# A change to a kernel

A Trainium2 kernel in raw Bass for eight cores. Each change is traced through the code before it is run; then its result is given, and at the end why.

## The inputs

From the reference program:

~~~python
kernel_name = 'mk_conv_seq_d2_conv_nchw192_9d1003'
~~~

The reference program's inputs, by name, type and shape, before any split over the cores:

~~~text
x: float32 [4, 192, 128, 128]
L0_conv_g1: float32 [192]
L0_conv_b1: float32 [192]
L0_conv_w_qkv: float32 [576, 192, 1, 1]
L0_conv_w_dw: float32 [576, 1, 3, 3]
L0_conv_temp: float32 [6, 1, 1]
L0_conv_w_head: float32 [6, 6, 3, 3]
L0_conv_w_proj: float32 [192, 192, 1, 1]
L0_conv_g2: float32 [192]
L0_conv_b2: float32 [192]
L0_conv_w_fc1: float32 [384, 192]
L0_conv_b_fc1: float32 [384]
L0_conv_w_fc2: float32 [192, 384]
L0_conv_b_fc2: float32 [192]
L0_conv_w_sa: float32 [1, 192, 3, 3]
L0_conv_b_sa: float32 [1]
L1_conv_ln_w: float32 [192]
L1_conv_ln_b: float32 [192]
L1_conv_in_proj_w: float32 [384, 192]
L1_conv_conv_w: float32 [192, 1, 3, 3]
L1_conv_conv_b: float32 [192]
L1_conv_x_proj_w: float32 [4, 20, 192]
L1_conv_dt_proj_w: float32 [4, 192, 12]
L1_conv_dt_proj_b: float32 [4, 192]
L1_conv_A_log: float32 [4, 192, 4]
L1_conv_Ds: float32 [4, 192]
L1_conv_out_norm_w: float32 [192]
L1_conv_out_norm_b: float32 [192]
L1_conv_out_proj_w: float32 [192, 192]
~~~

## The kernel

This version passes the check below. Parts that the changes do not touch are left out, as marked.

~~~python
import concourse.bass as bass
from concourse import mybir
from contextlib import ExitStack
import numpy as np
FP32 = mybir.dt.float32
BF16 = mybir.dt.bfloat16
FP32R = mybir.dt.float32r
ALU = mybir.AluOpType
ACT = mybir.ActivationFunctionType
AXX = mybir.AxisListType.X
B, C, HH, WW = 1, 192, 128, 128
CORES, IMAGES = 8, 4
L = HH * WW
P = 96
ROWS = 4
NPX = ROWS * WW
CHUNKS = HH // ROWS
HEADS, HD = 6, 32
HID = 384
TAPS = [(dy, dx) for dy in range(3) for dx in range(3)]
PLANE = (HH + 2) * (WW + 2)
LN_EPS = 1e-5
DMA = 16
# ... lines 24 to 29 left out
        self.pairs = b * (CHUNKS // 2) + self.half
# ... lines 31 to 33 left out
        self.is_first = known and self.s == 0
        self.is_real = not known or 0 <= self.s < CHUNKS
        self.is_last = known and self.s == CHUNKS
        self.is_convolved = self.is_real or self.is_last
    def back(self, k):
        return Chunk(self.b, self.j, self.i - k)
# ... lines 40 to 52 left out
def attention_statistics(nc, d):
    with ExitStack() as ctx:
        def sb(name, shape, dt=FP32):
            return ctx.enter_context(nc.sbuf_tensor("a_" + name, shape, dt))
        def ps(name, shape):
            return ctx.enter_context(nc.psum_tensor("a_" + name, shape, FP32))
# ... lines 59 to 61 left out
        def sem(name):
            sems.append(nc.alloc_semaphore("a_" + name))
            return sems[-1]
        PRODS = 6
        mean_w = sb("mean_w", [P, P])
        ones = sb("ones", [P, P])
        ident = sb("ident", [P, P])
# ... lines 69 to 75 stand in the diff
        head_mask = sb("head_mask", [P, 2, 3, C])
        head_conv = sb("head_conv", [P, 2, 3, C])
        consts = sb("consts", [P, 2])
        x_sum = sb("x_sum", [P, NPX])
        sq_sum = sb("sq_sum", [P, NPX])
# ... lines 81 to 95 stand in the diff
        qkt = sb("qkt", [128, ROWS, 2, 2, P])
        gs = sb("gs", [P, 2, HD])
# ... lines 98 to 100 left out
        nk = sb("nk", [P, 2, HD])
        nqs = sb("nqs", [P, 2])
        nks = sb("nks", [P, 2, HD])
        s_pad = sb("s_pad", [P, 2, HD + 2])
        mx = sb("mx", [P, 2])
        ex = sb("ex", [P, 2, HD])
        sm = sb("sm", [P, 2])
# ... lines 108 to 119 stand in the diff
        end_loaded = sem("end_loaded")
        v_prep = sem("v_prep")
# ... lines 122 to 124 left out
        v_stored = [sem(f"v_stored{p}") for p in range(2)]
        border_zero = sem("border_zero")
        square_seq = sem("square_seq")
        k_squared = sem("k_squared")
# ... lines 129 to 133 left out
        xc_ready = sem("xc_ready")
        sq_ready = sem("sq_ready")
# ... lines 136 to 142 stand in the diff
        zero_row_ready = sem("zero_row_ready")
        zeros_ready = sem("zeros_ready")
        carried = sem("carried")
        raw_ready = sem("raw_ready")
# ... lines 147 to 163 stand in the diff
        x1v = d["x1"].rearrange("b (h p) n -> b p h n", h=2)
        vv = d["v"].rearrange("b (h p) n -> b p h n", h=2)
# ... lines 166 to 168 left out
        def _(sp):
# ... lines 170 to 173 left out
            def store_x1(k):
                sp.wait_ge(x1_ready, k.q + 1)
                sp.dma_start(x1v[k.b, :, :, bass.ds(k.s * NPX, NPX)], x1[k.p][:]).then_inc(x1_stored[k.p], DMA)
            def store_v(k):
                sp.wait_ge(qkv_evac, k.q * 6 + 6)
                px = bass.ds((k.s * ROWS + 1) * WW, NPX)
                sp.dma_start(vv[k.b, :, :, px], v_raw[k.p][:]).then_inc(v_stored[k.p], DMA)
# ... lines 181 to 204 left out
            for dst, src in loads:
                sp.dma_start(dst[:], src).then_inc(w_loaded, DMA)
            for dst, src in end_loads:
                sp.dma_start(dst[:], src).then_inc(end_loaded, DMA)
            sp.wait_ge(zero_row_ready, 1)
            for row in (0, HH + 1):
                for h in range(2):
                    sp.dma_start(vv[0, :, h, row * WW:(row + 1) * WW], zeros[:]).then_inc(border_zero, DMA)
# ... lines 213 to 216 left out
            for p in range(2):
                sp.wait_ge(v_stored[p], DMA * B * CHUNKS // 2)
            sp.wait_ge(mt_stored, DMA * B)
        @block.gpsimd
        def _(pool):
# ... lines 222 to 231 left out
            last.then_inc(w_ready, 1)
            def clear(rows):
                z = zeros[:, None, None, :].to_broadcast(rows.shape)
                nc.gpsimd.tensor_tensor(rows, z, z, ALU.add).then_inc(zeros_ready, 1)
            def sum_x(k):
                pool.wait_ge(x_loaded[k.p], (k.pairs + 1) * DMA)
                pool.wait_ge(mu_ready, k.q)
                nc.gpsimd.tensor_tensor(x_sum[:], x_in[k.p][:, 0], x_in[k.p][:, 1], ALU.add).then_inc(x_summed, 1)
            def sum_squares(k):
                pool.wait_ge(sq_ready, k.q + 1)
                pool.wait_ge(var_ready, k.q)
                nc.gpsimd.tensor_tensor(sq_sum[:], sq[:, 0], sq[:, 1], ALU.add).then_inc(sq_summed, 1)
            def start(b):
                pool.wait_ge(zero_row_ready, 1)
                pool.wait_ge(img_done, b)
                clear(raw[0][:, :, 0:2, 1:WW + 1])
            def add(k, t):
# ... lines 249 to 265 stand in the diff
                if k.back(1).is_real:
                    sum_squares(k.back(1))
                if k.back(3).is_convolved:
                    for t in range(1, 9):
                        add(k.back(3), t)
# ... lines 271 to 312 stand in the diff
                mu = stat_ps[:].unsqueeze(1).broadcast_to([P, 2, NPX])
                nc.vector.tensor_tensor(xc[k.p][:], x_in[k.p][:], mu, ALU.subtract).then_inc(xc_ready, 1)
# ... lines 315 to 342 stand in the diff
                    nc.vector.tensor_tensor(head_w[:, :, 3 * dx:3 * dx + 3, :], head_w[:, :, 3 * dx:3 * dx + 3, :],
                                            head_mask[:], ALU.mult).then_inc(v_prep, 1)
                dve.wait_ge(v_prep, 3)
                hw = head_w[:].rearrange("p h (x y) c -> p h x y c", x=3)
                for h in range(2):
                    nc.vector.tensor_tensor(head_conv[:, h], hw[:, h, :, 0, :], hw[:, h, :, 1, :], ALU.add).then_inc(v_prep, 1)
                dve.wait_ge(v_prep, 5)
                for h in range(2):
                    last = nc.vector.tensor_tensor(head_conv[:, h], head_conv[:, h], hw[:, h, :, 2, :], ALU.add)
                last.then_inc(head_ready, 1)
            def end(b):
                prepare_head()
                n = [0]
                def link(ins):
                    n[0] += 1
                    ins.then_inc(fin_v, 1)
# ... lines 359 to 361 left out
                dve.wait_ge(gram_done, (b + 1) * (CHUNKS + 1))
                dve.wait_ge(k_squared, (b + 1) * (CHUNKS + 1))
# ... lines 364 to 400 left out
                for h in range(2):
                    for j in range(3):
                        r = slice(32 * j, 32 * j + 32)
                        last = nc.vector.tensor_scalar(attn_bd[r, h, r], ex[r, h], sm[r, h:h + 1], None, ALU.mult)
# ... lines 405 to 407 left out
                dve.wait_ge(mt_stored, b * DMA)
                nc.vector.tensor_copy(mt[:], mt_ps).then_inc(img_done, 1)
# ... lines 410 to 458 stand in the diff
                chunk, tap = divmod(k.c * PTAPS + t - PRODS, PTAPS)
# ... lines 460 to 472 stand in the diff
                        act.wait_ge(square_seq, k.c * 2 + h)
                    ins = nc.scalar.activation(k_squares[:, rows], kc[k.p][:, h, rows], ACT.Square,
                                               accum_out=k_sums[:, h, k.c:k.c + 1])
                    ins.then_inc(square_seq, 1)
# ... lines 477 to 518 stand in the diff
                nc.scalar.activation(nqs[:], nq[:], ACT.Sqrt, bias=consts[:, 1:2])
                nc.scalar.activation(nks[:], nk[:], ACT.Sqrt, bias=consts[:, 1:2]).then_inc(fin_s, 1)
                nc.scalar.preload_act_table_set("natural_log_exp_and_others")
                act.wait_ge(fin_v, b * FIN_V + 14)
                for h in range(2):
                    last = nc.scalar.activation(ex[:, h], conv_ps[:, h], ACT.Exp, bias=mx[:, h:h + 1],
                                                accum_out=sm[:, h:h + 1])
                last.then_inc(fin_s, 1)
            nc.scalar.preload_act_table_set("natural_log_exp_and_others")
# ... lines 528 to 580 stand in the diff
                nc.tensor.matmul(stat_ps[:], mean_w[:], sq_sum[:], start=True, stop=True).then_inc(var_ready, 1)
# ... lines 582 to 603 stand in the diff
                    last = nc.tensor.matmul(nk_ps[:, h], ones[:], dk[:, h], start=True, stop=True)
                last.then_inc(fin_t, 1)
# ... lines 606 to 608 left out
                for o in range(2):
                    for n, (h, dx) in enumerate((h, dx) for h in range(2) for dx in range(3)):
                        last = nc.tensor.matmul(conv_ps[:, o], head_conv[:, h, dx, o * P:(o + 1) * P],
                                                s_pad[:, h, dx:dx + HD], start=(n == 0), stop=(n == 5))
# ... lines 613 to 618 left out
def attention_and_mlp(nc, d):
    with ExitStack() as ctx:
        def sb(name, shape, dt=FP32):
            return ctx.enter_context(nc.sbuf_tensor("b_" + name, shape, dt))
        def ps(name, shape):
            return ctx.enter_context(nc.psum_tensor("b_" + name, shape, FP32))
# ... lines 625 to 627 left out
        def sem(name):
            sems.append(nc.alloc_semaphore("b_" + name))
            return sems[-1]
# ... lines 631 to 636 stand in the diff
        w2_high, w2_low = sb("w2_high", [128, 3, C], FP32R), sb("w2_low", [128, 3, C], FP32R)
        w2 = sb("w2", [128, 3, C])
        b2 = sb("b2", [P, 2])
        wsa = sb("wsa", [P, 2, 9])
        consts = sb("consts", [P, 2])
        zeros = sb("zeros", [9 * PLANE // 1300, 1300])
        mt = sb("mt", [P, 2, C])
        x1 = [sb(f"x1{p}", [P, 2, NPX]) for p in range(2)]
        wdw = sb("wdw", [P, 6, 9])
        raw = [sb(f"raw{p}", [P, 2, ROWS + 2, WW + 2]) for p in range(2)]
        prod = [sb(f"prod{i}", [P, ROWS, WW]) for i in range(PRODS)]
        v = [sb(f"v{p}", [P, 2, ROWS, WW]) for p in range(2)]
        x2 = [sb(f"x2{p}", [P, 2, NPX]) for p in range(2)]
# ... lines 650 to 654 left out
        rstd = sb("rstd", [P, 2, NPX])
# ... lines 656 to 661 left out
        o_ps = ps("o_ps", [P, 2, NPX])
        stat_ps = ps("stat_ps", [P, NPX])
# ... lines 664 to 666 left out
        w_loaded = sem("w_loaded")
        w_ready = sem("w_ready")
# ... lines 669 to 674 left out
        conv_seq = sem("conv_seq")
        prod_ready = sem("prod_ready")
        add_seq = sem("add_seq")
# ... lines 678 to 680 left out
        x2_ready = sem("x2_ready")
# ... lines 682 to 685 left out
        ln_done = sem("ln_done")
        r_ready = sem("r_ready")
        xr_done = sem("xr_done")
# ... lines 689 to 697 left out
        y_ready = sem("y_ready")
# ... lines 699 to 705 stand in the diff
        class Turn:
            def __init__(self, j, i, b=0):
                self.j, self.i, self.p, self.b = j, i, i % 2, b
                self.q = 2 * j + i
                self.pairs = j + i // 2
                known = isinstance(j, int)
                self.is_first = known and self.q == 0
                self.is_real = not known or 0 <= self.q < TOTAL
            def back(self, k):
                return Turn(self.j, self.i - k, self.b)
# ... lines 716 to 730 left out
        def _(sp):
            def load(b, s, p, waits=True):
                if waits:
                    sp.wait_ge(x2_ready, b * CHUNKS + s - 1)
                px = bass.ds(s * NPX, NPX)
                sp.dma_start(x1[p][:], x1v[b, :, :, px]).then_inc(xv_loaded[p], DMA)
# ... lines 737 to 740 left out
            def store_x2(b, s, p):
                sp.wait_ge(x2_ready, b * CHUNKS + s + 1)
                sp.dma_start(x2v[b, :, :, bass.ds(s * NPX, NPX)], x2[p][:]).then_inc(x2_stored[p], DMA)
# ... lines 744 to 795 left out
        def _(pool):
# ... lines 797 to 811 left out
            def add(k, t):
                pool.wait_ge(prod_ready, k.q * PTAPS + t + 1)
                if t == 1:
                    if k.q >= 2:
                        pool.wait_ge(o_ready, k.q - 1)
                    first = prod[(k.q * PTAPS) % PRODS][:]
                else:
                    pool.wait_ge(add_seq, k.q * PSUMS + t - 1)
                    first = v[k.p][:, 1]
                nc.gpsimd.tensor_tensor(v[k.p][:, 1], first, prod[(k.q * PTAPS + t) % PRODS][:], ALU.add).then_inc(add_seq, 1)
# ... lines 822 to 836 left out
        def _(dve):
            dve.wait_ge(w_loaded, DMA * len(loads))
            dve.wait_ge(w_ready, 1)
            nc.vector.tensor_copy(w1_high[:], w1[:])
            nc.vector.tensor_copy(w2_high[:], w2[:]).then_inc(w_high, 1)
            dve.wait_ge(w_high, 1)
            nc.vector.tensor_tensor(w1_low[:], w1[:], w1_high[:].bitcast(FP32), ALU.subtract)
            nc.vector.tensor_tensor(w2_low[:], w2[:], w2_high[:].bitcast(FP32), ALU.subtract).then_inc(w_split, 1)
            def center(k):
                dve.wait_ge(mu_ready, k.q + 1)
                dve.wait_ge(x2_ready, k.q + 1)
                dve.wait_ge(xg_ready, k.q)
                mu = stat_ps[:].unsqueeze(1).broadcast_to([P, 2, NPX])
                nc.vector.tensor_tensor(xn[k.p][:], x2[k.p][:], mu, ALU.subtract).then_inc(xc_ready, 1)
            def add_x1(k):
                dve.wait_ge(xv_loaded[k.p], (k.pairs + 1) * IN_DMAS * DMA)
                dve.wait_ge(o_ready, k.q + 1)
# ... lines 854 to 860 stand in the diff
                r = rstd[:, 1:2, :].broadcast_to([P, 2, NPX])
                nc.vector.tensor_tensor(xn[k.p][:], xn[k.p][:], r, ALU.mult).then_inc(xr_done, 1)
                dve.wait_ge(xr_done, k.q + 1)
                for h in range(2):
                    last = nc.vector.tensor_scalar(xg[k.p][:, h], xn[k.p][:, h], ln_gb[:, h, 0:1], ln_gb[:, h, 1:2],
                                                   ALU.mult, ALU.add)
# ... lines 867 to 885 left out
            def conv(k, lo, hi):
                if not k.is_real:
                    return
                for t in range(lo, hi):
                    dy, dx = TAPS[t]
                    window = raw[k.p][:, 0, dy:dy + ROWS, dx:dx + WW]
                    w = wdw[:, 4, t:t + 1]
                    if t == 0:
                        dve.wait_ge(xv_loaded[k.p], (k.pairs + 1) * IN_DMAS * DMA)
                        if k.q >= 2:
                            dve.wait_ge(o_ready, k.q - 1)
                        ins = nc.vector.tensor_scalar(v[k.p][:, 0], window, w, None, ALU.mult)
                    else:
                        dve.wait_ge(conv_seq, k.q * VTAPS + t)
                        ins = nc.vector.scalar_tensor_tensor(v[k.p][:, 0], window, w, v[k.p][:, 0], ALU.mult, ALU.add)
                    ins.then_inc(conv_seq, 1)
# ... lines 902 to 929 left out
        def _(act):
# ... lines 931 to 953 left out
            def products(k, lo, hi):
                if not k.is_real:
                    return
                for t in range(lo, hi):
                    if t == 0:
                        act.wait_ge(xv_loaded[k.p], (k.pairs + 1) * IN_DMAS * DMA)
                    chunk, tap = divmod(k.q * PTAPS + t - PRODS, PTAPS)
                    if chunk >= 0:
                        act.wait_ge(add_seq, chunk * PSUMS + max(tap, 1))
                    dy, dx = TAPS[t]
                    nc.scalar.activation(prod[(k.q * PTAPS + t) % PRODS][:], raw[k.p][:, 1, dy:dy + ROWS, dx:dx + WW],
                                         ACT.Identity, scale=wdw[:, 5, t:t + 1], bias=consts[:, 1:2]).then_inc(prod_ready, 1)
# ... lines 966 to 1054 left out
def gate_and_scan_inputs(nc, d):
    with ExitStack() as ctx:
        def sb(name, shape, dt=FP32):
            return ctx.enter_context(nc.sbuf_tensor("c_" + name, shape, dt))
        def ps(name, shape):
            return ctx.enter_context(nc.psum_tensor("c_" + name, shape, FP32))
# ... lines 1061 to 1063 left out
        def sem(name):
            sems.append(nc.alloc_semaphore("c_" + name))
            return sems[-1]
        mean_w = sb("mean_w", [P, P])
        ones = sb("ones", [P, P])
        ln_gb = sb("ln_gb", [P, 2, 2])
# ... lines 1070 to 1074 left out
        consts = sb("consts", [P, 2])
        b_half = sb("b_half", [P, 1])
        bias_in = sb("bias_in", [P, 4])
        x2 = [sb(f"x2{p}", [P, 2, NPX]) for p in range(2)]
# ... lines 1079 to 1087 left out
        prod = [sb(f"prod{p}", [P, 2, ROWS, WW]) for p in range(2)]
        rstd = sb("rstd", [P, 2, NPX])
        raw = [sb(f"raw{p}", [P, 2, ROWS + 2, WW + 2]) for p in range(2)]
# ... lines 1091 to 1101 left out
        w_loaded = sem("w_loaded")
        w_ready = sem("w_ready")
# ... lines 1104 to 1107 left out
        bias_ready = sem("bias_ready")
# ... lines 1109 to 1111 left out
        prod_ready = sem("prod_ready")
# ... lines 1113 to 1122 left out
        ln_done = sem("ln_done")
        r_ready = sem("r_ready")
# ... lines 1125 to 1130 left out
        carried = sem("carried")
        raw_ready = sem("raw_ready")
        conv_seq = sem("conv_seq")
# ... lines 1134 to 1138 left out
        VTAPS = 16
        loads = [(ln_gb, d["ln3_gb"]), (w_in, d["w_in"]), (cw, d["cw"]), (cb, d["cb"]), (w_x, d["w_x"]), (b_sa, d["b_sa"])]
# ... lines 1141 to 1144 left out
        def _(sp):
# ... lines 1146 to 1166 left out
            def store_u(k):
                lo, hi = 1 if k.is_first else 0, 1 if k.is_last else ROWS
# ... lines 1169 to 1270 left out
        def _(dve):
# ... lines 1272 to 1279 left out
            def conv(k, lo, hi):
                if lo == 0:
                    dve.wait_ge(raw_ready, k.c + 1)
                    dve.wait_ge(u_ready, k.c - 1) if not k.is_first else dve.wait_ge(u_ready, k.c)
                for i in range(lo, hi):
                    (dy, dx), h, t = TAPS[i // 2], i % 2, i // 2
                    window = raw[k.p][:, h, dy:dy + ROWS, dx:dx + WW]
                    w = cw[:, h, t:t + 1]
                    if t == 0:
                        ins = nc.vector.tensor_scalar(acc[k.p][:, h], window, w, None, ALU.mult)
                    else:
                        dve.wait_ge(conv_seq, k.c * VTAPS + i - 1)
                        ins = nc.vector.scalar_tensor_tensor(acc[k.p][:, h], window, w, acc[k.p][:, h], ALU.mult, ALU.add)
                    ins.then_inc(conv_seq, 1)
# ... lines 1294 to 1311 left out
            def step(k):
                now, older = k.back(1), k.back(3)
# ... lines 1314 to 1325 left out
        def _(act):
# ... lines 1327 to 1344 left out
            def rows_above(k):
                if k.is_first:
                    act.wait_ge(zeros_ready, k.b * 2 + 1)
                    return
                act.wait_ge(conv_seq, k.back(1).c * VTAPS)
                act.wait_ge(prod_ready, k.back(1).c)
                act.wait_ge(raw_ready, k.c)
                nc.scalar.copy(raw[k.p][:, :, 0:2, 1:WW + 1],
                               raw[1 - k.p][:, :, ROWS:ROWS + 2, 1:WW + 1]).then_inc(carried, 1)
                if k.is_last:
                    act.wait_ge(zeros_ready, k.b * 2 + 2)
                    act.wait_ge(carried, (k.b + 1) * CHUNKS)
                    act.sem_inc(raw_ready, 1)
# ... lines 1358 to 1423 left out
            def project(k, outs):
                pe.wait_ge(xg_ready, k.q + 1)
                for t in outs:
                    if t == 0:
                        pe.wait_ge(x_evac, k.q * 2)
                    if t == 2:
                        pe.wait_ge(z_ready, k.q)
                    for h in range(2):
                        last = nc.tensor.matmul(xz_ps[t][:], w_in[:, h, P * t:P * t + P], xg[k.p][:, h],
                                                start=(h == 0), stop=(h == 1))
                    last.then_inc(xz_ready, 1)
# ... lines 1435 to 1474 left out
        def sb(name, shape, dt=FP32):
            return ctx.enter_context(nc.sbuf_tensor("t_" + name, shape, dt))
# ... lines 1477 to 1479 left out
        def sem(name):
            sems.append(nc.alloc_semaphore("t_" + name))
            return sems[-1]
# ... lines 1483 to 1502 left out
        turned = sem("turned")
# ... lines 1504 to 1545 left out
            def turn(n):
                columns = rows[BY_COL:2 * BY_COL, :].rearrange("p (h w) -> p w h", w=STRIP)
                nc.vector.tensor_copy(cut(flat[BY_COL:2 * BY_COL, :], n).rearrange("p (w h) -> p w h", h=HH),
                                      columns[:, n * STEP_COLS:(n + 1) * STEP_COLS, :]).then_inc(by_col, 1)
# ... lines 1550 to 1575 left out
LANES = 128
# ... lines 1577 to 1588 left out
        self.first = k == order[0]
# ... lines 1590 to 1622 left out
    tiles = [[(True, False, 0, False, forward), (True, True, 1, False, forward)],
             [(False, False, 2, True, backward), (False, True, 1, False, forward),
              (False, True, 3, True, backward), (False, False, 0, False, range(OUT_UNITS))]]
# ... lines 1626 to 1630 left out
        x.gives, x.begun, x.added, x.products = gives, begun, added, products
        x.row, x.slot = row, row % ROW_DEPTH
# ... lines 1633 to 1644 left out
        def sb(name, shape, dt=FP32):
            return ctx.enter_context(nc.sbuf_tensor("d_" + name, shape, dt))
        def ps(name, shape):
            return ctx.enter_context(nc.psum_tensor("d_" + name, shape, FP32))
# ... lines 1649 to 1651 left out
        def sem(name):
            sems.append(nc.alloc_semaphore("d_" + name))
            return sems[-1]
# ... lines 1655 to 1663 left out
        ident = sb("ident", [LANES, LANES])
# ... lines 1665 to 1691 left out
        w_loaded = sem("w_loaded")
# ... lines 1693 to 1700 left out
        raw_ready = sem("raw_ready")
# ... lines 1702 to 2123 left out
        def sb(name, shape, dt=FP32):
            return ctx.enter_context(nc.sbuf_tensor("e_" + name, shape, dt))
        def ps(name, shape):
            return ctx.enter_context(nc.psum_tensor("e_" + name, shape, FP32))
# ... lines 2128 to 2130 left out
        def sem(name):
            sems.append(nc.alloc_semaphore("e_" + name))
            return sems[-1]
        mean_w = sb("mean_w", [P, P])
        ln_gb = sb("ln_gb", [P, 2, 2])
        w_out = sb("w_out", [P, 2, C])
        consts = sb("consts", [P, 2])
# ... lines 2138 to 2147 left out
        rstd = sb("rstd", [P, 2, NPX])
        stat_ps = [ps(f"stat_ps{i}", [P, NPX]) for i in range(2)]
        o_ps = [ps(f"o_ps{p}", [P, 2, NPX]) for p in range(2)]
        w_loaded = sem("w_loaded")
        w_ready = sem("w_ready")
# ... lines 2153 to 2160 left out
        ln_done = sem("ln_done")
        r_ready = sem("r_ready")
# ... lines 2163 to 2168 left out
        loads = [(ln_gb, d["ln4_gb"]), (w_out, d["w_out"])]
# ... lines 2170 to 2178 left out
            def back(self, k):
                return Chunk(self.j, self.i - k)
# ... lines 2181 to 2204 left out
            def turn(b, j, i, more):
                store(b, j * DEEP + i, i)
                for load, ahead in ((load_zx, DEEP), (load_y, 2 * DEEP - 1)):
                    s, p = j * DEEP + i + ahead, (i + ahead) % DEEP
                    if not isinstance(j, int) or s < CHUNKS:
                        load(b, s, p)
                    elif more:
                        load(b + 1, s - CHUNKS, p)
# ... lines 2213 to 2310 left out
            def project(k, o):
                if o == 0:
                    pe.wait_ge(yz_ready, k.q + 1)
                    if not k.is_first:
                        pe.wait_ge(out_ready, k.q - 1)
                for h in range(2):
                    last = nc.tensor.matmul(o_ps[k.i % 2][:, o], w_out[:, h, P * o:P * o + P], yz[k.p][:, h],
                                            start=(h == 0), stop=(h == 1))
                if o == 1:
                    last.then_inc(o_ready, 1)
# ... lines 2321 to 2338 left out
def layout(inputs):
    a = {k: np.asarray(v) for k, v in inputs.items()}
    C, P = 192, 96
# ... lines 2342 to 2453 left out
~~~

## The check

Each version is built for the chip and then run in the instruction-level simulator with its race detector on. The run must end, and the outputs must be finite and agree with the reference within bounds. A version can fail by a data race, a semaphore race, a deadlock, NaN or inf, wrong values, a read of memory that it has not written, or a refusal by the build. The simulator fills memory that was never written with NaN and refuses most reads of bytes that still belong to an earlier tile.

## Change 1, to the kernel above

~~~diff
--- before.py
+++ after.py
@@ -69,7 +69,7 @@
         ln_gb = sb("ln_gb", [P, 2, 2])
         wqkv = sb("wqkv", [P, 2, 3 * C])
         wdw = sb("wdw", [P, 6, 9])
-        qdiag = sb("qdiag", [P, 9, P])
+        qkv_bias = sb("qkv_bias", [P, 6])
         wproj = sb("wproj", [P, 2, C])
         temp = sb("temp", [P, 2])
         head_w = sb("head_w", [P, 2, 9, C])
@@ -81,15 +81,14 @@
         x_in = [sb(f"x_in{p}", [P, 2, NPX]) for p in range(2)]
         xc = [sb(f"xc{p}", [P, 2, NPX]) for p in range(2)]
         sq = sb("sq", [P, 2, NPX])
-        rstd = sb("rstd", [P, 2, NPX])
+        log_var = sb("log_var", [P, NPX])
         x1 = [sb(f"x1{p}", [P, 2, NPX]) for p in range(2)]
         raw = [sb(f"raw{p}", [P, 4, ROWS + 2, WW + 2]) for p in range(2)]
         v_raw = [sb(f"v_raw{p}", [P, 2, NPX]) for p in range(2)]
         zeros = sb("zeros", [P, WW])
-        prod = [sb(f"prod{i}", [P, ROWS + 2, WW]) for i in range(PRODS)]
-        qc = [sb(f"qc{p}", [P, ROWS + 2, WW]) for p in range(2)]
+        prod = [sb(f"prod{i}", [P, ROWS, WW]) for i in range(PRODS)]
+        qc = [sb(f"qc{p}", [P, 2, ROWS, WW]) for p in range(2)]
         kc = [sb(f"kc{p}", [P, 2, ROWS, WW]) for p in range(2)]
-        q_low = [sb(f"q_low{p}", [P, 1, WW]) for p in range(2)]
         k_squares = sb("k_squares", [P, ROWS, WW])
         k_sums = sb("k_sums", [P, 2, CHUNKS + 1])
         k_sum = sb("k_sum", [P, 2])
@@ -108,12 +107,12 @@
         attn_bd = sb("attn_bd", [P, 2, P])
         mt = sb("mt", [P, 2, C])
         stat_ps = ps("stat_ps", [P, NPX])
-        kt_ps = ps("kt_ps", [128, 2, 2, P])
+        turn_ps = ps("turn_ps", [128, 2, 2, P])
         qkv_ps = [ps(f"qkv_ps{p}", [P, NPX]) for p in range(2)]
-        qt_ps = [ps(f"qt_ps{p}", [128, 2, 2, P]) for p in range(2)]
-        gram_ps = ps("gram_ps", [P, 2, 512])
+        acc_ps = [ps(f"acc_ps{h}", [P, ROWS, WW]) for h in range(3)]
+        gram_ps = ps("gram_ps", [P, 2, 2 * P])
         nk_ps = stat_ps[:, 0:2 * P].rearrange("p (h d) -> p h d", h=2)
-        conv_ps = kt_ps[0:P, 0, 0, 0:2 * HD].rearrange("p (h d) -> p h d", h=2)
+        conv_ps = turn_ps[0:P, 0, 0, 0:2 * HD].rearrange("p (h d) -> p h d", h=2)
         mt_ps = qkv_ps[0][:, 0:2 * C].rearrange("p (h d) -> p h d", h=2)
         w_loaded = sem("w_loaded")
         w_ready = sem("w_ready")
@@ -136,7 +135,6 @@
         var_ready = sem("var_ready")
         ln_done = sem("ln_done")
         r_ready = sem("r_ready")
-        xr_done = sem("xr_done")
         x1_ready = sem("x1_ready")
         qkv_ready = sem("qkv_ready")
         qkv_evac = sem("qkv_evac")
@@ -147,17 +145,16 @@
         conv_seq = sem("conv_seq")
         prod_ready = sem("prod_ready")
         add_seq = sem("add_seq")
-        q_row_ready = sem("q_row_ready")
-        qt_ready = sem("qt_ready")
-        qt_evac = sem("qt_evac")
-        kt_ready = sem("kt_ready")
-        kt_evac = sem("kt_evac")
+        bias_ready = sem("bias_ready")
+        bias_taken = sem("bias_taken")
+        turned = sem("turned")
+        turn_evac = sem("turn_evac")
         gram_done = sem("gram_done")
         fin_v = sem("fin_v")
         fin_s = sem("fin_s")
         fin_t = sem("fin_t")
         FIN_V, FIN_S, FIN_T = 16, 2, 3
-        VTAPS, PTAPS, PSUMS = 27, 9, 8
+        VTAPS, PTAPS, PSUMS, TURNS = 27, 9, 8, 4
         loads = [(ident, d["ident"][0:P, 0:P]), (wdw, d["wdw"]), (ln_gb, d["ln1_gb"]), (wqkv, d["wqkv"])]
         end_loads = [(wproj, d["wproj"]), (temp, d["temp"]), (head_w, d["head_w"]), (head_mask, d["head_mask"])]
         xv = d["x"].rearrange("b (h p) n -> b p h n", h=2)
@@ -249,17 +246,16 @@
                 pool.wait_ge(prod_ready, k.c * PTAPS + t + 1)
                 if t == 1:
                     if k.c >= 2:
-                        pool.wait_ge(qt_ready, k.c * 2 - 2)
+                        pool.wait_ge(turned, (k.c - 1) * TURNS)
                     first = prod[(k.c * PTAPS) % PRODS][:]
                 else:
                     pool.wait_ge(add_seq, k.c * PSUMS + t - 1)
-                    first = qc[k.p][:]
-                nc.gpsimd.tensor_tensor(qc[k.p][:], first, prod[(k.c * PTAPS + t) % PRODS][:], ALU.add).then_inc(add_seq, 1)
+                    first = qc[k.p][:, 1]
+                nc.gpsimd.tensor_tensor(qc[k.p][:, 1], first, prod[(k.c * PTAPS + t) % PRODS][:], ALU.add).then_inc(add_seq, 1)
             def step(k):
                 if isinstance(k.j, int) and k.s == CHUNKS + 2:
                     pool.wait_ge(conv_seq, k.back(3).c * VTAPS)
                     pool.wait_ge(prod_ready, k.back(3).c * PTAPS)
-                    pool.wait_ge(q_row_ready, k.back(3).c)
                     clear(raw[0][:, :, 2:3, 1:WW + 1])
                 if k.is_real:
                     sum_x(k)
@@ -271,42 +267,28 @@
             image_loop(pool, step, LATE, start)
         @block.vector
         def _(dve):
-            dve.wait_ge(w_loaded, DMA * len(loads))
-            for t in range(9):
-                last = nc.vector.tensor_scalar(qdiag[:, t, :], ident[:], wdw[:, 0, t:t + 1], None, ALU.mult)
-            last.then_inc(w_ready, 1)
-            dve.wait_ge(w_ready, 2)
-            def conv(k, tiles, op0, row=0):
-                done = k.c * VTAPS + op0
-                for t, (dy, dx) in enumerate(TAPS):
-                    for h, (src, out) in enumerate(tiles):
-                        window = raw[k.p][:, src, dy + row:dy + ROWS, dx:dx + WW]
+            dve.wait_ge(bias_ready, 1)
+            nc.vector.tensor_copy(qkv_bias[:], acc_ps[0][:, 0, 0:6]).then_inc(bias_taken, 1)
+            def conv(k, lo, hi):
+                if lo == 0:
+                    dve.wait_ge(raw_ready, k.c + 1)
+                    if k.c >= 2:
+                        dve.wait_ge(turned, (k.c - 1) * TURNS)
+                        dve.wait_ge(k_squared, k.c - 1)
+                tiles = ((2, kc[k.p][:, 0]), (3, kc[k.p][:, 1]), (0, qc[k.p][:, 0]))
+                for t in range(lo, hi):
+                    dy, dx = TAPS[t]
+                    for n, (src, out) in enumerate(tiles):
+                        window = raw[k.p][:, src, dy:dy + ROWS, dx:dx + WW]
                         w = wdw[:, src, t:t + 1]
+                        if k.c or t:
+                            dve.wait_ge(conv_seq, k.c * VTAPS + 3 * (t - 1) + n + 1)
                         if t == 0:
-                            ins = nc.vector.tensor_scalar(out, window, w, None, ALU.mult)
+                            ins = nc.vector.tensor_scalar(acc_ps[n][:], window, w, None, ALU.mult)
                         else:
-                            dve.wait_ge(conv_seq, done + len(tiles) * (t - 1) + h + 1)
-                            ins = nc.vector.scalar_tensor_tensor(out, window, w, out, ALU.mult, ALU.add)
+                            ins = nc.vector.scalar_tensor_tensor(out if t == 8 else acc_ps[n][:], window, w,
+                                                                 acc_ps[n][:], ALU.mult, ALU.add)
                         ins.then_inc(conv_seq, 1)
-            def carry(k):
-                if k.is_first:
-                    return
-                dve.wait_ge(conv_seq, k.back(1).c * VTAPS)
-                dve.wait_ge(q_row_ready, k.back(1).c)
-                dve.wait_ge(prod_ready, k.back(1).c * PTAPS)
-                dve.wait_ge(raw_ready, k.c)
-                nc.vector.tensor_copy(raw[k.p][:, :, 0:2, 1:WW + 1],
-                                      raw[1 - k.p][:, :, ROWS:ROWS + 2, 1:WW + 1]).then_inc(carried, 1)
-            def conv_k(k):
-                dve.wait_ge(raw_ready, k.c + 1)
-                if k.c >= 2:
-                    dve.wait_ge(kt_ready, k.c * 2 - 2)
-                    dve.wait_ge(k_squared, k.c - 1)
-                conv(k, [(2, kc[k.p][:, 0]), (3, kc[k.p][:, 1])], 0)
-            def conv_q(k):
-                if k.c >= 2:
-                    dve.wait_ge(qt_ready, k.c * 2 - 2)
-                conv(k, [(0, q_low[k.p][:])], 18, 3)
             def center(k):
                 dve.wait_ge(mu_ready, k.q + 1)
                 dve.wait_ge(x1_ready, k.q)
@@ -315,28 +297,23 @@
             def normalize(k):
                 dve.wait_ge(r_ready, k.q + 1)
                 dve.wait_ge(xc_ready, k.q + 1)
-                r = rstd[:, 1:2, :].broadcast_to([P, 2, NPX])
-                nc.vector.tensor_tensor(xc[k.p][:], xc[k.p][:], r, ALU.mult).then_inc(xr_done, 1)
-                dve.wait_ge(xr_done, k.q + 1)
                 dve.wait_ge(x1_stored[k.p], k.pairs * DMA)
                 if not k.is_first:
                     dve.wait_ge(qkv_ready, k.q * 6 - 6)
                 for h in range(2):
-                    last = nc.vector.tensor_scalar(x1[k.p][:, h], xc[k.p][:, h], ln_gb[:, h, 0:1], ln_gb[:, h, 1:2],
-                                                   ALU.mult, ALU.add)
+                    last = nc.vector.scalar_tensor_tensor(x1[k.p][:, h], xc[k.p][:, h], ln_gb[:, h, 0:1], stat_ps[:],
+                                                          ALU.mult, ALU.mult)
                 last.then_inc(x1_ready, 1)
             def step(k):
                 now, older = k.back(1), k.back(3)
                 if now.is_real:
                     center(now)
-                if k.back(2).is_convolved:
-                    carry(k.back(2))
                 if older.is_convolved:
-                    conv_k(older)
+                    conv(older, 0, 6)
                 if now.is_real:
                     normalize(now)
                 if older.is_convolved:
-                    conv_q(older)
+                    conv(older, 6, 9)
             def prepare_head():
                 dve.wait_ge(end_loaded, DMA * len(end_loads))
                 for dx in range(3):
@@ -410,49 +387,50 @@
             image_loop(dve, step, LATE, end=end)
         @block.scalar
         def _(act):
-            act.wait_ge(w_ready, 2)
+            act.wait_ge(w_ready, 1)
+            act.wait_ge(w_loaded, DMA * len(loads))
+            act.wait_ge(bias_taken, 1)
             def square(k):
                 act.wait_ge(xc_ready, k.q + 1)
                 act.wait_ge(sq_summed, k.q)
                 nc.scalar.activation(sq[:], xc[k.p][:], ACT.Square).then_inc(sq_ready, 1)
             def deviation(k):
                 act.wait_ge(var_ready, k.q + 1)
-                act.wait_ge(xr_done, k.q)
-                nc.scalar.activation(rstd[:, 0], stat_ps[:], ACT.Ln, bias=consts[:, 0:1]).then_inc(ln_done, 1)
+                nc.scalar.activation(log_var[:], stat_ps[:], ACT.Ln, bias=consts[:, 0:1]).then_inc(ln_done, 1)
                 act.wait_ge(ln_done, k.q + 1)
-                nc.scalar.activation(rstd[:, 1], rstd[:, 0], ACT.Exp, scale=-0.5, bias=consts[:, 1:2]).then_inc(r_ready, 1)
+                nc.scalar.activation(stat_ps[:], log_var[:], ACT.Exp, scale=-0.5, bias=consts[:, 1:2]).then_inc(r_ready, 1)
             def rows_above(k):
                 if k.is_first:
                     act.wait_ge(zeros_ready, k.b * 2 + 1)
+                    return
+                act.wait_ge(conv_seq, k.back(1).c * VTAPS)
+                act.wait_ge(prod_ready, k.back(1).c * PTAPS)
+                act.wait_ge(raw_ready, k.c)
+                nc.scalar.copy(raw[k.p][:, :, 0:2, 1:WW + 1],
+                               raw[1 - k.p][:, :, ROWS:ROWS + 2, 1:WW + 1]).then_inc(carried, 1)
                 if k.is_last:
                     act.wait_ge(zeros_ready, k.b * 2 + 2)
                     act.wait_ge(carried, (k.b + 1) * CHUNKS)
                     act.sem_inc(raw_ready, 1)
-            def take_qkv(k, tiles):
-                if 0 in tiles:
-                    if k.c >= 2:
-                        act.wait_ge(conv_seq, (k.c - 1) * VTAPS)
-                        act.wait_ge(q_row_ready, k.c - 1)
-                        act.wait_ge(carried, k.c - 1)
-                for t in tiles:
-                    act.wait_ge(qkv_ready, k.q * 6 + t + 1)
-                    if t < 4:
-                        nc.scalar.copy(raw[k.p][:, t, 2:ROWS + 2, 1:WW + 1],
-                                       qkv_ps[t % 2][:].rearrange("p (r w) -> p r w", w=WW)).then_inc(qkv_evac, 1)
-                    else:
-                        act.wait_ge(v_stored[k.p], k.pairs * DMA)
-                        nc.scalar.copy(v_raw[k.p][:, t - 4], qkv_ps[t % 2][:]).then_inc(qkv_evac, 1)
-                    if t == 3:
-                        act.wait_ge(qkv_evac, k.q * 6 + 4)
-                        act.wait_ge(carried, k.c)
-                        act.sem_inc(raw_ready, 1)
-            def take_q(k, i):
-                act.wait_ge(gram_done, k.c)
-                act.wait_ge(qt_ready, k.c * 2 + i + 1)
-                nc.scalar.copy(qkt[:, 2 * i:2 * i + 2, :, 0, :], qt_ps[i][:]).then_inc(qt_evac, 1)
-            def take_k(k, i):
-                act.wait_ge(kt_ready, k.c * 2 + i + 1)
-                nc.scalar.copy(qkt[:, 2 * i:2 * i + 2, :, 1, :], kt_ps[:]).then_inc(kt_evac, 1)
+            def take_qkv(k, t):
+                act.wait_ge(qkv_ready, k.q * 6 + t + 1)
+                if t < 4:
+                    nc.scalar.activation(raw[k.p][:, t, 2:ROWS + 2, 1:WW + 1],
+                                         qkv_ps[t % 2][:].rearrange("p (r w) -> p r w", w=WW), ACT.Identity,
+                                         bias=qkv_bias[:, t:t + 1]).then_inc(qkv_evac, 1)
+                else:
+                    act.wait_ge(v_stored[k.p], k.pairs * DMA)
+                    nc.scalar.activation(v_raw[k.p][:, t - 4], qkv_ps[t % 2][:], ACT.Identity,
+                                         bias=qkv_bias[:, t:t + 1]).then_inc(qkv_evac, 1)
+                if t == 3:
+                    act.wait_ge(qkv_evac, k.q * 6 + 4)
+                    act.wait_ge(carried, k.c)
+                    act.sem_inc(raw_ready, 1)
+            def take_turned(k, i, of_k):
+                if i == 0 and not of_k:
+                    act.wait_ge(gram_done, k.c)
+                act.wait_ge(turned, k.c * TURNS + 2 * i + of_k + 1)
+                nc.scalar.copy(qkt[:, 2 * i:2 * i + 2, :, of_k, :], turn_ps[:]).then_inc(turn_evac, 1)
             def product(k, t):
                 if t == 0:
                     act.wait_ge(raw_ready, k.c + 1)
@@ -460,13 +438,10 @@
                 if chunk >= 0:
                     act.wait_ge(add_seq, chunk * PSUMS + max(tap, 1))
                 dy, dx = TAPS[t]
-                out = prod[(k.c * PTAPS + t) % PRODS]
-                nc.scalar.activation(out[:, 0:ROWS], raw[k.p][:, 1, dy:dy + ROWS, dx:dx + WW], ACT.Identity,
-                                     scale=wdw[:, 1, t:t + 1], bias=consts[:, 1:2])
-                nc.scalar.activation(out[:, ROWS:ROWS + 2], raw[k.p][:, 0, dy + 1:dy + 3, dx:dx + WW], ACT.Identity,
-                                     scale=wdw[:, 0, t:t + 1], bias=consts[:, 1:2]).then_inc(prod_ready, 1)
+                nc.scalar.activation(prod[(k.c * PTAPS + t) % PRODS][:], raw[k.p][:, 1, dy:dy + ROWS, dx:dx + WW], ACT.Identity,
+                                     scale=wdw[:, 1, t:t + 1], bias=consts[:, 1:2]).then_inc(prod_ready, 1)
             def square_k(k):
-                act.wait_ge(conv_seq, k.c * VTAPS + 18)
+                act.wait_ge(conv_seq, (k.c + 1) * VTAPS)
                 rows = slice(1 if k.is_first else 0, 1 if k.is_last else ROWS)
                 for h in range(2):
                     if k.c or h:
@@ -477,42 +452,42 @@
                 act.wait_ge(square_seq, k.c * 2 + 2)
                 act.sem_inc(k_squared, 1)
             def step(k):
-                older = k.back(3)
+                newer, older, oldest = k.back(2), k.back(3), k.back(4)
                 def products(lo, hi):
                     for n in range(lo, hi):
                         if older.is_convolved:
                             product(older, n)
-                def take(tiles):
-                    if k.back(2).is_real:
-                        take_qkv(k.back(2), tiles)
-                def take_turned(i):
-                    if k.back(4).is_convolved:
-                        take_q(k.back(4), i)
-                        take_k(k.back(4), i)
+                def take(t):
+                    if newer.is_real:
+                        take_qkv(newer, t)
+                def turned_rows(i, of_k):
+                    if oldest.is_convolved:
+                        take_turned(oldest, i, of_k)
                 products(0, 1)
                 if k.back(1).is_real:
                     square(k.back(1))
-                if k.back(2).is_convolved:
-                    rows_above(k.back(2))
-                take([0])
+                if newer.is_convolved:
+                    rows_above(newer)
+                turned_rows(0, 0)
+                take(0)
                 products(1, 2)
-                take([1])
+                take(1)
                 products(2, 3)
-                take([2])
+                turned_rows(0, 1)
                 if k.back(1).is_real:
                     deviation(k.back(1))
-                take([3])
+                take(2)
                 products(3, 4)
-                take([4])
-                products(4, 5)
-                take([5])
-                products(5, 6)
-                take_turned(0)
+                take(3)
+                turned_rows(1, 0)
+                products(4, 6)
+                take(4)
+                turned_rows(1, 1)
                 products(6, 7)
-                take_turned(1)
+                take(5)
                 products(7, 9)
-                if older.is_convolved:
-                    square_k(older)
+                if oldest.is_convolved:
+                    square_k(oldest)
             def end(b):
                 nc.scalar.preload_act_table_set("sqrt_and_others")
                 act.wait_ge(fin_v, b * FIN_V + 6)
@@ -528,53 +503,43 @@
             image_loop(act, step, LATE, end=end)
         @block.tensor
         def _(pe):
-            pe.wait_ge(w_ready, 2)
+            pe.wait_ge(w_ready, 1)
             pe.wait_ge(w_loaded, DMA * len(loads))
-            def q_row(k):
-                pe.wait_ge(raw_ready, k.c + 1)
-                if k.c:
-                    pe.wait_ge(qt_evac, k.c * 2 - 1)
-                for t, (dy, dx) in enumerate(TAPS):
-                    last = nc.tensor.matmul(qt_ps[0][:, 0, 0], raw[k.p][:, 0, dy, dx:dx + WW],
-                                            qdiag[:, t], start=(t == 0), stop=(t == 8))
-                last.then_inc(q_row_ready, 1)
-            def q_transpose(k, i):
-                pe.wait_ge(qt_evac, k.c * 2)
-                pe.wait_ge(add_seq, (k.c + 1) * PSUMS)
-                nc.tensor.transpose(qt_ps[i][:, 1 - i, 0], qc[k.p][:, ROWS + i], ident[:])
-                for r in range(2):
-                    last = nc.tensor.transpose(qt_ps[i][:, r, 1], qc[k.p][:, 2 * i + r], ident[:])
-                if i == 1:
+            for t in range(6):
+                for h in range(2):
+                    last = nc.tensor.matmul(acc_ps[0][:, 0, t:t + 1], wqkv[:, h, t * P:(t + 1) * P], ln_gb[:, h, 1:2],
+                                            start=(h == 0), stop=(h == 1))
+            last.then_inc(bias_ready, 1)
+            def turn(k, i, of_k):
+                if of_k or i:
                     pe.wait_ge(conv_seq, (k.c + 1) * VTAPS)
-                    last = nc.tensor.transpose(qt_ps[i][:, 1, 0], q_low[k.p][:, 0], ident[:])
-                last.then_inc(qt_ready, 1)
-            def k_transpose(k, i):
-                pe.wait_ge(conv_seq, k.c * VTAPS + 18)
-                pe.wait_ge(kt_evac, k.c * 2 + i)
+                else:
+                    pe.wait_ge(add_seq, (k.c + 1) * PSUMS)
+                    pe.wait_ge(conv_seq, (k.c + 1) * VTAPS)
+                pe.wait_ge(turn_evac, k.c * TURNS + 2 * i + of_k)
+                source = kc if of_k else qc
                 for r in range(2):
                     for h in range(2):
-                        last = nc.tensor.transpose(kt_ps[:, r, h], kc[k.p][:, h, 2 * i + r], ident[:])
-                last.then_inc(kt_ready, 1)
+                        last = nc.tensor.transpose(turn_ps[:, r, h], source[k.p][:, h, 2 * i + r], ident[:])
+                last.then_inc(turned, 1)
             def gram(k):
-                pe.wait_ge(qt_evac, k.c * 2 + 2)
-                pe.wait_ge(kt_evac, k.c * 2 + 2)
+                pe.wait_ge(turn_evac, (k.c + 1) * TURNS)
                 rows = range(1 if k.is_first else 0, 1 if k.is_last else ROWS)
                 for n, r in enumerate(rows):
                     for h in range(2):
-                        last = nc.tensor.matmul(gram_ps[:, h, 0:2 * P], qkt[:, r, h, 0], qkt[:, r, h],
-                                                start=k.is_first and n == 0, stop=True, skip_group_check=True)
+                        last = nc.tensor.matmul(gram_ps[:, h], qkt[:, r, h, 0], qkt[:, r, h],
+                                                start=k.is_first and n == 0 and h == 0, stop=True, skip_group_check=True)
                 last.then_inc(gram_done, 1)
-            def qkv(k, tiles):
+            def qkv(k, t):
                 pe.wait_ge(x1_ready, k.q + 1)
-                for t in tiles:
-                    pe.wait_ge(qkv_evac, k.q * 6 + t - 1 if t >= 2 else k.q * 6)
-                    for h in range(2):
-                        last = nc.tensor.matmul(qkv_ps[t % 2][:], wqkv[:, h, t * P:(t + 1) * P], x1[k.p][:, h],
-                                                start=(h == 0), stop=(h == 1))
-                    last.then_inc(qkv_ready, 1)
+                pe.wait_ge(qkv_evac, k.q * 6 + t - 1 if t >= 2 else k.q * 6)
+                for h in range(2):
+                    last = nc.tensor.matmul(qkv_ps[t % 2][:], wqkv[:, h, t * P:(t + 1) * P], x1[k.p][:, h],
+                                            start=(h == 0), stop=(h == 1))
+                last.then_inc(qkv_ready, 1)
             def mean(k):
                 pe.wait_ge(x_summed, k.q + 1)
-                pe.wait_ge(r_ready, k.q)
+                pe.wait_ge(x1_ready, k.q)
                 nc.tensor.matmul(stat_ps[:], mean_w[:], x_sum[:], start=True, stop=True).then_inc(mu_ready, 1)
             def variance(k):
                 pe.wait_ge(sq_summed, k.q + 1)
@@ -582,22 +547,28 @@
             def start(b):
                 pe.wait_ge(img_done, b)
             def step(k):
-                if k.back(2).is_real:
-                    qkv(k.back(2), range(0, 3))
+                newer, oldest = k.back(2), k.back(4)
+                def project(*tiles):
+                    if newer.is_real:
+                        for t in tiles:
+                            qkv(newer, t)
+                def turn_rows(i, of_k):
+                    if oldest.is_convolved:
+                        turn(oldest, i, of_k)
+                turn_rows(0, 0)
+                project(0, 1)
+                turn_rows(0, 1)
                 if k.back(1).is_real:
                     variance(k.back(1))
-                if k.back(2).is_real:
-                    qkv(k.back(2), range(3, 6))
+                project(2, 3)
+                turn_rows(1, 0)
+                project(4)
+                turn_rows(1, 1)
+                project(5)
+                if oldest.is_convolved:
+                    gram(oldest)
                 if k.is_real:
                     mean(k)
-                if k.back(4).is_convolved:
-                    for i in range(2):
-                        q_transpose(k.back(4), i)
-                        k_transpose(k.back(4), i)
-                if k.back(3).is_convolved:
-                    q_row(k.back(3))
-                if k.back(4).is_convolved:
-                    gram(k.back(4))
             def end(b):
                 pe.wait_ge(fin_v, b * FIN_V + 2)
                 for h in range(2):
@@ -631,6 +602,7 @@
         PRODS, VTAPS, PTAPS, PSUMS, IN_DMAS = 6, 9, 9, 8, 3
         mean_w = sb("mean_w", [P, P])
         ln_gb = sb("ln_gb", [P, 2, 2])
+        ln1_gb = sb("ln1_gb", [P, 2, 2])
         w1 = sb("w1", [P, 2, HID])
         b1 = sb("b1", [128, 3])
         w1_high, w1_low = sb("w1_high", [P, 2, HID], FP32R), sb("w1_low", [P, 2, HID], FP32R)
@@ -699,7 +671,7 @@
         y_gelu = sem("y_gelu")
         taps_ready = sem("taps_ready")
         taps_copied = sem("taps_copied")
-        loads = [(ln_gb, d["ln2_gb"]), (w1, d["w1"]), (b1, d["b1"]), (w2, d["w2"]), (b2, d["b2"]), (wsa, d["wsa"]), (wdw, d["wdw"])]
+        loads = [(ln_gb, d["ln2_gb"]), (ln1_gb, d["ln1_gb"]), (w1, d["w1"]), (b1, d["b1"]), (w2, d["w2"]), (b2, d["b2"]), (wsa, d["wsa"]), (wdw, d["wdw"])]
         x1v, vv, x2v, yv = (d[k].rearrange("b (h p) n -> b p h n", h=2) for k in ("x1", "v", "x2", "y"))
         planes = d["planes"][:, 0:9 * PLANE].rearrange("b (t r c) -> b t r c", t=9, c=WW + 2)
         TOTAL = B * CHUNKS
@@ -854,7 +826,10 @@
                 dve.wait_ge(x2_stored[k.p], k.pairs * DMA)
                 if not k.is_first:
                     dve.wait_ge(x2_summed, k.q - 1)
-                nc.vector.tensor_tensor(x2[k.p][:], x1[k.p][:], o_ps[:], ALU.add).then_inc(x2_ready, 1)
+                for h in range(2):
+                    last = nc.vector.scalar_tensor_tensor(x2[k.p][:, h], x1[k.p][:, h], ln1_gb[:, h, 1:2], o_ps[:, h],
+                                                          ALU.add, ALU.add)
+                last.then_inc(x2_ready, 1)
             def normalize(k):
                 dve.wait_ge(r_ready, k.q + 1)
                 dve.wait_ge(xc_ready, k.q + 1)
~~~

### Trace

1. Hunks in order.
- Buffers: `qdiag`, `rstd` and `q_low` go. `qkv_bias` [P,6] and `log_var` [P,NPX] arrive. `prod` shrinks to ROWS rows, and `qc` becomes [P,2,ROWS,WW].
- PSUM: `turn_ps` replaces `kt_ps`, `acc_ps` (three) replaces `qt_ps` (two), `gram_ps` becomes [P,2,2P], and `conv_ps` aliases `turn_ps`.
- Semaphores: `xr_done`, `q_row_ready`, `qt_*` and `kt_*` go. `bias_ready`, `bias_taken`, `turned` and `turn_evac` arrive, with TURNS = 4.
- Pool: `add` waits on `turned` and sums into `qc[k.p][:, 1]`. The bottom-row clear loses one wait.
- Vector: bias copy, three-tile `conv` accumulating in PSUM, `carry` removed, `normalize` reads `stat_ps`.
- Scalar: waits at the top, Exp into `stat_ps`, carry moved here, biased evacuation, `take_turned`, `square_k` one step later.
- Tensor: bias matmuls, `turn`, one-bank `gram`, `mean` waits `x1_ready`, new order.
- Second kernel: `ln1_gb` loaded and added in `add_x1`.

2. Space. PSUM banks: stat 1, turn 1 (384 fp32 = 1536 B), qkv 2, acc 3 (4*128 fp32 = 2048 B each), gram 1 (2*192*4 = 1536 B). The total is 8 of 8. SBUF in the first kernel falls: -3456 qdiag, -2048 rstd/log_var, -6144 prod, +2048 qc, -1024 q_low, +24 bias. The second grows by 16 B of payload.

3. Bias start-up. PE waits `w_ready` 1 and `w_loaded`, then runs twelve N=1 matmuls into columns 0..5 of `acc_ps[0]`. Does `start` on column t+1 spoil column t? By the Trainium skill's PSUM page `first_mm` clears bits, not data, and column t is complete by then. The copy reads exactly those six columns after `bias_ready`. Does the first conv write to `acc_ps[0]` race with that copy? `conv` waits `raw_ready` 1, which ACT raises after `act.wait_ge(bias_taken, 1)`. Ordered. Vector no longer waits for `w_ready` or `w_loaded` itself, but `bias_ready` follows both on PE. The pool's count is now the only increment of `w_ready` and all printed waits ask for 1.

4. Conv counts. Wait is `k.c * 27 + 3*(t-1) + n + 1`. Chunk 0, t=1, n=0: 1, the tile's t=0 write. Chunk 1, t=0, n=2: 27-3+3 = 27, the preceding t=8 of that accumulator. Chunk 32, t=8, n=2: 864+24 = 888, the t=7 increment. Each read of an accumulator is behind its own write. Each `scalar_tensor_tensor` has one PSUM tensor input and fp32 output, both legal. The three taps per t give 27 = VTAPS. Tile 1 is covered by the nine products.

5. Carry on ACT. For chunk c it overwrites `raw[k.p]` rows 0:2, last read by chunk c-2. `conv_seq` (c-1)*27 and `prod_ready` (c-1)*9 cover both readers. The source, rows 4:6 of chunk c-1, is covered by `raw_ready` c. `take_qkv` lost its own waits: are rows 2:6 of chunk c-2 free? `rows_above(newer)` ran before `take(0)` on the same queue with those waits. The carry of c-1 also read these rows. Chunk c-1 at t=3 waited `carried` c-1 on ACT in the previous step, so that read is complete too. PE no longer reads `raw`, so dropping `q_row_ready` leaves no reader unguarded.

6. Last chunk. c=32 is not first, so it passes the early return, copies, and makes `carried` 32 = CHUNKS. Zeros wait is 2. The pool clears row 2 at s=34 after `conv_seq` 31*27, which is chunk 30 finished in step 33. The carry of chunk 31 reads rows 4:6, disjoint from row 2. `raw_ready` becomes 33, matching the last conv.

7. Statistics bank. Sequence for chunk q: mean (PE), center (DVE), variance (PE), Ln then Exp back into the bank (ACT), two reads (DVE), next mean. Variance waits `sq_summed`, which follows `sq_ready` and `xc_ready`. Exp follows `ln_done`. `normalize` follows `r_ready`. The next `mean` waits `x1_ready` k.q. Is `log_var` overwritten too early? `var_ready` q+1 descends from the mean that waited `x1_ready` q, which follows `r_ready` q. Closed. No two engines touch the bank together. The value is (xc*g)*r, as intended.

8. Turn counts. PE for (i, of_k) waits evac c*4 + 2i + of_k. ACT waits turned one higher. In order (0,0),(0,1),(1,0),(1,1) the waits are 0..3 and 1..4 for c=0, and 40..43 and 41..44 for c=10. Reads of `qc[:,1]` wait for `add_seq` (c+1)*8, and those of `kc` and `qc[:,0]` wait for `conv_seq` (c+1)*27. Reuse of `qc` and `kc` at c waits `turned` (c-1)*4, all of c-2, plus `k_squared` c-1 for kc. `qkt` reuse waits `gram_done` c before the first copy. Shapes match: [128,2,2,96] on both sides.

9. Gram in one bank. Could two groups sharing the bank lose a sum? Only `k.is_first and n == 0 and h == 0` starts. It clears bits over the bank and quadrants 0-2. The first h=1 matmul finds clear bits in disjoint columns and overwrites, and later ones add. That is the first idiom the skill's PSUM page gives. The reads of `gram_ps` in the end section are left out.

10. Deadlock, middle step i=20. PE turns chunk 16 (0,0): needs pool and DVE work of step 19. qkv0,1 need `x1_ready` 19 from step 19. Turn (0,1) needs ACT's first `take_turned`, preceded only by product 0, square(19) and the carry of 18, which needs `conv_seq` 17*27, done in step 19. Variance needs square(19) via pool. qkv2,3 need take 0 and 1, neither waiting on variance. ACT's deviation follows PE variance. Take 2, take 3 and turn (1,0) follow qkv2,3. qkv4 needs take 2, turn (1,1) needs evac +3, qkv5 needs take 3, gram needs evac +4. All are met in ACT order. Product 6 waits `add_seq` 17*8+1, whose pool add needs product 1 and `turned` 64, complete in step 19. Mean(20) waits for normalize(19), which needs deviation(19), conv taps 0..5 and `qkv_ready` 18*6, chunks 0..17, done in step 19. No cycle.

11. Prologue and tail. At i=1 there is no newer or oldest chunk: square, pool, variance, deviation and normalize run in a line. At i=36 oldest is 32: turn, take, gram and `square_k` run, giving `gram_done` and `k_squared` 33, as `end` asks. `square_k` waits (c+1)*27, already reached. `conv_ps` in `turn_ps` is written after PE's gram waited for all evacuations; `nk_ps` reuses `stat_ps` after `fin_v` on DVE.

12. Values. q, k, v receive W·beta as a bias on evacuation; padding rows stay zero, as a zero-padded conv of the projection needs. x1 is stored without beta, and the second kernel forms (x1 + beta) + o. `ln1_gb` is among `loads`, and DVE waits `DMA * len(loads)`. `o_ps[:, h]` is the only PSUM tensor input. `x2_ready` rises on the second half. Other uses of x1, and how `d` is filled, stand in left-out lines.

13. Weighing. No fault was found. The riskiest new access is ACT overwriting `raw[k.p]` without the old waits of `take_qkv`, closed by the waits of step 5, `act.wait_ge(conv_seq, k.back(1).c * VTAPS)` among them; next is the shared gram bank, closed by its single start. What remains is unseen readers of `gram_ps` and x1. The forecast is a pass.

Verdict before the run: it passes the check (chance of passing: 85 in 100).

### Result

The version passed the check. It also gave the right result on a Trainium2 chip.

## Why change 1 passed

A near version failed with a data race:

~~~text
RaceCondition: Single-core race (core 0)
WRITE(a_acc_ps0) without proper synchronization with prior op READ(a_acc_ps0) which is DVE instruction #35, but this WRITE is only synchronized with DVE instructions through #34.
[cut]
~~~

From that version to this one:

~~~diff
--- before.py
+++ after.py
@@ -282,8 +282,9 @@
                         window = raw[k.p][:, src, dy:dy + ROWS, dx:dx + WW]
                         w = wdw[:, src, t:t + 1]
+                        if k.c or t:
+                            dve.wait_ge(conv_seq, k.c * VTAPS + 3 * (t - 1) + n + 1)
                         if t == 0:
                             ins = nc.vector.tensor_scalar(acc_ps[n][:], window, w, None, ALU.mult)
                         else:
-                            dve.wait_ge(conv_seq, k.c * VTAPS + 3 * (t - 1) + n + 1)
                             ins = nc.vector.scalar_tensor_tensor(out if t == 8 else acc_ps[n][:], window, w,
                                                                  acc_ps[n][:], ALU.mult, ALU.add)
~~~

The three `acc_ps` banks are now reused for every chunk. Tap 0 of chunk c+1 overwrites `acc_ps[n]`, which tap 8 of chunk c still reads while it writes `out`. The protecting lines are `if k.c or t:` and `dve.wait_ge(conv_seq, k.c * VTAPS + 3 * (t - 1) + n + 1)`. For c=1, t=0, n=0 the count is 27 - 3 + 1 = 25, which is exactly chunk 0's tap 8 on bank 0.

The near version waited only for t > 0. Its last wait in chunk 0 (t=8, n=2) asks 24, the increment of t=7, n=2. The next DVE instruction is the t=8, n=0 read. That fits "READ(a_acc_ps0)", #35, with synchronization through #34. The pair is therefore likely chunk 0's tap 8 read and chunk 1's tap 0 write.

`raw_ready` 2 does not help. The carry behind it waits `conv_seq` for `k.back(1).c` = 0, so 0. The `turned` wait starts only at `k.c >= 2`.

The rule comes from the message: between two VectorE instructions, a write needs synchronization with the prior read even though both are on one engine. The shared gram bank holds by its single start, the first idiom of the Trainium skill's PSUM page.

The trace in hindsight. The forecast was right. Step 4 decided it. It recounts the tap 0 wait across chunks: 27 - 3 + 3 = 27 for n=2, the last read of that accumulator, and the same formula gives 25 for n=0. Step 13 ranks the `raw` overwrite and the gram bank first, while the near run failed at the accumulator reuse that step 4 had closed. The clean run settles for the simulator the doubts left on unseen lines: the readers of `gram_ps` in step 9, and the other uses of x1 and the filling of `d` in step 12. The chip gave the right result too. The near version on a chip: not run, and the Trainium skill measures same-engine read-after-write, not this write-after-read.

To carry over. When a change moves a running sum into buffers shared by successive chunks, check that the first write of each chunk waits for the last read of the previous one, even on the same engine, and compute that wait at c=1, t=0 for every buffer.
